# Source of the router logits for the Vector engine's top-2 selection (`best`, `which`) in the hand-synchronised decoder kernel

A Trainium2 kernel in raw Bass, reviewed for correctness before it was run.

## The reference

~~~python
import numpy as np
import jax
import jax.numpy as jnp
def _softmax(x, axis=-1):
    return jax.nn.softmax(x, axis=axis)
def _gelu(x):
    return jax.nn.gelu(x, approximate=True)
def _silu(x):
    return jax.nn.silu(x)
def _sigmoid(x):
    return jax.nn.sigmoid(x)
def _layernorm(x, axis=-1, eps=1e-05):
    m = jnp.mean(x, axis=axis, keepdims=True)
    v = jnp.var(x, axis=axis, keepdims=True)
    return (x - m) / jnp.sqrt(v + eps)
def _scatter_add(tgt, idx, src, axis=0):
    return tgt.at[idx].add(src)
def _segment_sum(src, seg, n):
    return jax.ops.segment_sum(src, seg, n)
kernel_name = 'mk_decoder_postln_d1_seqx_r8_bbde1d'
def setup_inputs(seed: int=0):
    np.random.seed(seed)
    _w = jnp.asarray
    def _rec_inputs():
        import jax
        import jax.numpy as jnp
        _rk = jax.random.key(seed)
        x = -0.0002928 + 1 * jax.random.normal(jax.random.fold_in(_rk, 1), (32, 128, 128), jnp.float32)
        _lenS = 128 - jax.random.randint(jax.random.fold_in(_rk, 7), (32,), 0, max(1, 128 // 4) + 1, jnp.int32)
        _lenS2 = 128 - jax.random.randint(jax.random.fold_in(_rk, 8), (32,), 0, max(1, 128 // 4) + 1, jnp.int32)
        _ctx_1024P = jax.random.normal(jax.random.fold_in(_rk, 11), (32, 16, 128), jnp.float32)
        _ctx_1024c = jax.random.dirichlet(jax.random.fold_in(_rk, 511), 0.3 * jnp.ones((16,), jnp.float32), (32, 128))
        _ctx_1024t = jnp.einsum('bsk,bkd->bsd', _ctx_1024c, _ctx_1024P)
        _ctx_1024t = _ctx_1024t * jax.lax.rsqrt(jnp.mean(jnp.square(_ctx_1024t)) + 1e-12) * 0.953939
        ctx_1024 = -1.39393e-06 + 0.999914 * (_ctx_1024t + 0.3 * jax.random.normal(jax.random.fold_in(_rk, 611), (32, 128, 128), jnp.float32))
        _validS = jnp.arange(128)[None, :] < _lenS[:, None]
        _validS2 = jnp.arange(128)[None, :] < _lenS2[:, None]
        _causal = jnp.tril(jnp.ones((128, 128), dtype=bool))
        mask_BxS2_if1 = jnp.where(jnp.ones((32, 128), dtype=bool), 1, 0).astype(jnp.int32)
        return (x, ctx_1024, mask_BxS2_if1)
    x, ctx_1024, mask_BxS2_if1 = _rec_inputs()
    def _L0_attn_setup():
        import jax, jax.numpy as jnp
        import numpy as np
        B_, L_, DIM_, DIN_, N_, DTR_, DCONV_ = (2, 256, 128, 256, 16, 64, 4)
        def _ssm_scan(deltaA, deltaB_u):
            def combine(e1, e2):
                a1, b1 = e1
                a2, b2 = e2
                return (a2 * a1, a2 * b1 + b2)
            _, hs = jax.lax.associative_scan(combine, (deltaA, deltaB_u), axis=1)
            return hs
        key = jax.random.key(seed)
        ks = jax.random.split(key, 7)
        s = 0.02
        inp = {'x': jax.random.normal(ks[0], (B_, L_, DIM_), dtype=jnp.float32), 'W_in': jax.random.normal(ks[1], (DIM_, 2 * DIN_), dtype=jnp.float32) * s, 'conv_w': jax.random.normal(ks[2], (DIN_, 1, DCONV_), dtype=jnp.float32) * s, 'conv_b': jnp.zeros((DIN_,), dtype=jnp.float32), 'W_x': jax.random.normal(ks[3], (DIN_, DTR_ + 2 * N_), dtype=jnp.float32) * s, 'W_dt': jax.random.normal(ks[4], (DTR_, DIN_), dtype=jnp.float32) * s, 'b_dt': jnp.zeros((DIN_,), dtype=jnp.float32), 'W_out': jax.random.normal(ks[5], (DIN_, DIM_), dtype=jnp.float32) * s, 'A_log': jnp.log(jnp.broadcast_to(jnp.arange(1, N_ + 1, dtype=jnp.float32), (DIN_, N_))), 'D': jnp.ones((DIN_,), dtype=jnp.float32)}
        return inp
    _L0_attn_all = _L0_attn_setup()
    _L0_attn_in = {k: v for k, v in _L0_attn_all.items() if k in ('W_in', 'conv_w', 'conv_b', 'W_x', 'W_dt', 'b_dt', 'W_out', 'A_log', 'D')}
    del _L0_attn_all
    def _L0_xattn_setup():
        import jax, jax.numpy as jnp
        import numpy as np
        D_MODEL = 128
        N_HEADS = 16
        HEAD_DIM = D_MODEL // N_HEADS
        ROPE_BASE = 10000.0
        def apply_rope(x):
            b, s, h, d = x.shape
            h_half = d // 2
            theta = 1.0 / ROPE_BASE ** (jnp.arange(0, d, 2, dtype=jnp.float32) / d)
            idx_theta = jnp.arange(s, dtype=jnp.float32)[:, None] * theta[None, :]
            cos = jnp.cos(idx_theta)[None, :, None, :]
            sin = jnp.sin(idx_theta)[None, :, None, :]
            xs = x.reshape(b, s, h, h_half, 2)
            x0, x1 = (xs[..., 0], xs[..., 1])
            out = jnp.stack((x0 * cos - x1 * sin, x1 * cos + x0 * sin), axis=-1)
            return out.reshape(b, s, h, d)
        key = jax.random.key(seed)
        ks = jax.random.split(key, 8)
        B, S, D = (2, 256, D_MODEL)
        scale = 0.02
        return {'Q': jax.random.normal(ks[0], (B, S, D), dtype=jnp.float32), 'K': jax.random.normal(ks[1], (B, S, D), dtype=jnp.float32), 'V': jax.random.normal(ks[2], (B, S, D), dtype=jnp.float32), 'attention_mask': jnp.ones((B, S), dtype=jnp.int32), 'Wq': jax.random.normal(ks[3], (D, D), dtype=jnp.float32) * scale, 'Wk': jax.random.normal(ks[4], (D, D), dtype=jnp.float32) * scale, 'Wv': jax.random.normal(ks[5], (D, D), dtype=jnp.float32) * scale, 'Wo': jax.random.normal(ks[6], (D, D), dtype=jnp.float32) * scale, 'bo': jax.random.normal(ks[7], (D,), dtype=jnp.float32) * scale}
    _L0_xattn_all = _L0_xattn_setup()
    _L0_xattn_in = {k: v for k, v in _L0_xattn_all.items() if k in ('Wq', 'Wk', 'Wv', 'Wo', 'bo')}
    del _L0_xattn_all
    def _L0_ffn_setup():
        import jax, jax.numpy as jnp
        import numpy as np
        JITTER_EPS = 0.01
        def phi_routing(logits, jitter_eps=JITTER_EPS):
            m, sel = jax.lax.top_k(logits, 2)
            T, E = logits.shape
            m1 = m[:, :1]
            factor1 = jnp.maximum(jnp.abs(logits), m1)
            mask1 = (m1 - logits) / factor1 > 2.0 * jitter_eps
            p1 = jax.nn.softmax(jnp.where(mask1, -jnp.inf, logits), axis=-1)
            mult1 = jnp.take_along_axis(p1, sel[:, :1], axis=-1)
            m2 = m[:, 1:2]
            factor2 = jnp.maximum(jnp.abs(logits), m2)
            mask2 = (m2 - logits) / factor2 > 2.0 * jitter_eps
            drop_top1 = jnp.arange(E)[None, :] == sel[:, :1]
            p2 = jax.nn.softmax(jnp.where(mask2 | drop_top1, -jnp.inf, logits), axis=-1)
            mult2 = jnp.take_along_axis(p2, sel[:, 1:2], axis=-1)
            return (jnp.concatenate([mult1, mult2], axis=-1), sel)
        key = jax.random.key(seed)
        k = jax.random.split(key, 5)
        B, S, H, F, E = (1, 64, 128, 512, 8)
        return {'hidden_states': jax.random.normal(k[0], (B, S, H), jnp.float32), 'gate_w': jax.random.normal(k[1], (E, H), jnp.float32) * 0.02, 'w1': jax.random.normal(k[2], (E, F, H), jnp.float32) * 0.02, 'w2': jax.random.normal(k[3], (E, H, F), jnp.float32) * 0.02, 'w3': jax.random.normal(k[4], (E, F, H), jnp.float32) * 0.02}
    _L0_ffn_all = _L0_ffn_setup()
    _L0_ffn_in = {k: v for k, v in _L0_ffn_all.items() if k in ('gate_w', 'w1', 'w2', 'w3')}
    del _L0_ffn_all
    return {'x': x, 'ctx_1024': ctx_1024, 'mask_BxS2_if1': mask_BxS2_if1, 'L0_attn_W_in': _L0_attn_in['W_in'], 'L0_attn_conv_w': _L0_attn_in['conv_w'], 'L0_attn_conv_b': _L0_attn_in['conv_b'], 'L0_attn_W_x': _L0_attn_in['W_x'], 'L0_attn_W_dt': _L0_attn_in['W_dt'], 'L0_attn_b_dt': _L0_attn_in['b_dt'], 'L0_attn_W_out': _L0_attn_in['W_out'], 'L0_attn_A_log': _L0_attn_in['A_log'], 'L0_attn_D': _L0_attn_in['D'], 'L0_xattn_Wq': _L0_xattn_in['Wq'], 'L0_xattn_Wk': _L0_xattn_in['Wk'], 'L0_xattn_Wv': _L0_xattn_in['Wv'], 'L0_xattn_Wo': _L0_xattn_in['Wo'], 'L0_xattn_bo': _L0_xattn_in['bo'], 'L0_ffn_gate_w': _L0_ffn_in['gate_w'], 'L0_ffn_w1': _L0_ffn_in['w1'], 'L0_ffn_w2': _L0_ffn_in['w2'], 'L0_ffn_w3': _L0_ffn_in['w3']}
def reference(x, ctx_1024, mask_BxS2_if1, L0_attn_W_in, L0_attn_conv_w, L0_attn_conv_b, L0_attn_W_x, L0_attn_W_dt, L0_attn_b_dt, L0_attn_W_out, L0_attn_A_log, L0_attn_D, L0_xattn_Wq, L0_xattn_Wk, L0_xattn_Wv, L0_xattn_Wo, L0_xattn_bo, L0_ffn_gate_w, L0_ffn_w1, L0_ffn_w2, L0_ffn_w3):
    import jax
    import jax.numpy as jnp
    def _L0_attn_ref(x, W_in, conv_w, conv_b, W_x, W_dt, b_dt, W_out, A_log, D):
        import jax, jax.numpy as jnp
        import numpy as np
        B_, L_, DIM_, DIN_, N_, DTR_, DCONV_ = (2, 256, 128, 256, 16, 64, 4)
        def _ssm_scan(deltaA, deltaB_u):
            def combine(e1, e2):
                a1, b1 = e1
                a2, b2 = e2
                return (a2 * a1, a2 * b1 + b2)
            _, hs = jax.lax.associative_scan(combine, (deltaA, deltaB_u), axis=1)
            return hs
        b, l, dim = x.shape
        d_in, n = A_log.shape
        dt_rank = W_dt.shape[0]
        d_conv = conv_w.shape[-1]
        xr = x @ W_in
        xs, res = (xr[..., :d_in], xr[..., d_in:])
        xc = jax.lax.conv_general_dilated(xs.transpose(0, 2, 1), conv_w, (1,), [(d_conv - 1, 0)], dimension_numbers=('NCH', 'OIH', 'NCH'), feature_group_count=d_in) + conv_b[None, :, None]
        u = jax.nn.silu(xc.transpose(0, 2, 1))
        x_dbl = u @ W_x
        delta = jax.nn.softplus(x_dbl[..., :dt_rank] @ W_dt + b_dt)
        Bm = x_dbl[..., dt_rank:dt_rank + n]
        Cm = x_dbl[..., dt_rank + n:]
        A = -jnp.exp(A_log)
        deltaA = jnp.exp(delta[..., None] * A)
        deltaB_u = delta[..., None] * Bm[:, :, None, :] * u[..., None]
        hs = _ssm_scan(deltaA, deltaB_u)
        y = jnp.einsum('bldn,bln->bld', hs, Cm) + u * D
        y = y * jax.nn.silu(res)
        return y @ W_out
    def _L0_xattn_ref(Q, K, V, attention_mask, Wq, Wk, Wv, Wo, bo):
        import jax, jax.numpy as jnp
        import numpy as np
        D_MODEL = 128
        N_HEADS = 16
        HEAD_DIM = D_MODEL // N_HEADS
        ROPE_BASE = 10000.0
        def apply_rope(x):
            b, s, h, d = x.shape
            h_half = d // 2
            theta = 1.0 / ROPE_BASE ** (jnp.arange(0, d, 2, dtype=jnp.float32) / d)
            idx_theta = jnp.arange(s, dtype=jnp.float32)[:, None] * theta[None, :]
            cos = jnp.cos(idx_theta)[None, :, None, :]
            sin = jnp.sin(idx_theta)[None, :, None, :]
            xs = x.reshape(b, s, h, h_half, 2)
            x0, x1 = (xs[..., 0], xs[..., 1])
            out = jnp.stack((x0 * cos - x1 * sin, x1 * cos + x0 * sin), axis=-1)
            return out.reshape(b, s, h, d)
        b, s, d = Q.shape
        q = (Q @ Wq.T).reshape(b, s, N_HEADS, HEAD_DIM)
        k = (K @ Wk.T).reshape(b, s, N_HEADS, HEAD_DIM)
        v = (V @ Wv.T).reshape(b, s, N_HEADS, HEAD_DIM)
        q = apply_rope(q)
        k = apply_rope(k)
        scores = jnp.einsum('bnhd,bmhd->bhnm', q, k) / jnp.sqrt(jnp.float32(HEAD_DIM))
        pad = (attention_mask != 0)[:, None, None, :]
        scores = jnp.where(pad, scores, -jnp.inf)
        causal = jnp.tril(jnp.ones((s, s), dtype=bool))[None, None]
        scores = jnp.where(causal, scores, -jnp.inf)
        attn = jax.nn.softmax(scores, axis=-1)
        out = jnp.einsum('bhnm,bmhd->bnhd', attn, v).reshape(b, s, d)
        return out @ Wo.T + bo
    def _L0_ffn_ref(hidden_states, gate_w, w1, w2, w3):
        import jax, jax.numpy as jnp
        import numpy as np
        JITTER_EPS = 0.01
        def phi_routing(logits, jitter_eps=JITTER_EPS):
            m, sel = jax.lax.top_k(logits, 2)
            T, E = logits.shape
            m1 = m[:, :1]
            factor1 = jnp.maximum(jnp.abs(logits), m1)
            mask1 = (m1 - logits) / factor1 > 2.0 * jitter_eps
            p1 = jax.nn.softmax(jnp.where(mask1, -jnp.inf, logits), axis=-1)
            mult1 = jnp.take_along_axis(p1, sel[:, :1], axis=-1)
            m2 = m[:, 1:2]
            factor2 = jnp.maximum(jnp.abs(logits), m2)
            mask2 = (m2 - logits) / factor2 > 2.0 * jitter_eps
            drop_top1 = jnp.arange(E)[None, :] == sel[:, :1]
            p2 = jax.nn.softmax(jnp.where(mask2 | drop_top1, -jnp.inf, logits), axis=-1)
            mult2 = jnp.take_along_axis(p2, sel[:, 1:2], axis=-1)
            return (jnp.concatenate([mult1, mult2], axis=-1), sel)
        B, S, H = hidden_states.shape
        E = w1.shape[0]
        x = hidden_states.reshape(-1, H)
        logits = x @ gate_w.T
        routing_weights, selected = phi_routing(logits)
        T = x.shape[0]
        wte = jnp.zeros((T, E), x.dtype).at[jnp.arange(T)[:, None], selected].add(routing_weights)
        out = jnp.zeros_like(x)
        for e in range(E):
            h = jax.nn.silu(x @ w1[e].T) * (x @ w3[e].T)
            out = out + wte[:, e:e + 1] * (h @ w2[e].T)
        return out.reshape(B, S, H)
    x = _layernorm(x + _L0_attn_ref(x, L0_attn_W_in, L0_attn_conv_w, L0_attn_conv_b, L0_attn_W_x, L0_attn_W_dt, L0_attn_b_dt, L0_attn_W_out, L0_attn_A_log, L0_attn_D), axis=-1)
    x = _layernorm(x + _L0_xattn_ref(x, ctx_1024, ctx_1024, mask_BxS2_if1, L0_xattn_Wq, L0_xattn_Wk, L0_xattn_Wv, L0_xattn_Wo, L0_xattn_bo), axis=-1)
    x = _layernorm(x + _L0_ffn_ref(x, L0_ffn_gate_w, L0_ffn_w1, L0_ffn_w2, L0_ffn_w3), axis=-1)
    return x
_drawn_inputs = setup_inputs
def setup_inputs(seed=0):
    import zlib
    import numpy as np
    out = dict(_drawn_inputs(seed))
    spreads = {'L0_attn_conv_b': (0.0, 0.8), 'L0_attn_b_dt': (0.0, 0.8), 'L0_attn_D': (1.0, 0.6)}
    factors = {'L0_attn_W_in': 8.0,
     'L0_attn_conv_w': 8.0,
     'L0_attn_W_x': 8.0,
     'L0_attn_W_dt': 8.0,
     'L0_attn_W_out': 8.0,
     'L0_attn_A_log': 8.0,
     'L0_xattn_Wq': 8.0,
     'L0_xattn_Wk': 8.0,
     'L0_xattn_bo': 2.673,
     'L0_ffn_gate_w': 3.985,
     'L0_ffn_w1': 3.483,
     'L0_ffn_w2': 3.47,
     'L0_ffn_w3': 3.468}
    for name, (base, spread) in spreads.items():
        noise = np.random.default_rng([zlib.crc32(name.encode()), seed]).standard_normal(out[name].shape)
        drawn = base * np.exp(spread * noise) if base else spread * noise
        out[name] = jnp.asarray(drawn.astype(out[name].dtype))
    for name, factor in factors.items():
        out[name] = (out[name] * factor).astype(out[name].dtype)
    return out
~~~

## The kernel before

This version failed with a data race:

~~~text
PsumBankConflict: PSUM bank conflict (core 0): Activation READ(bank1) and the earlier DVE READ(bank1) both use PSUM bank 1, partitions 0-31, and nothing orders them: the earlier instruction is DVE instruction #142 and engine Activation is only synchronized with DVE instructions through #136. Two engines may not access one 2048-byte PSUM bank within the same 32-partition quadrant at the same time, reads included and whether or not their bytes overlap (here partitions 0-127 on DVE and 0-127 on Activation): the bank is one single-ported RAM per partition and the hardware does not arbitrate. On trn2 the NEFF runs to completion and NRT reports TRAINIUM_NC_ERROR_TYPE_PSUM_COLLISION (NRT_EXEC_COMPLETED_WITH_ERR, code 1004), a colliding read can return corrupted data and a colliding Activation or DVE write is mostly dropped; measured for every pairing of a PE write, an Activation read or write and a DVE read or write in one block, clean across quadrants and across banks. Order the two with a semaphore wait, or put them on different banks. (neuron-cc's scheduler fences such pairs, in a pass concourse does not run; Tile serializes the accesses to each PSUM bank.)
Prior Instruction I-4300 : DVE Max out=[dt.float32@m8_all_set+24:[[256, 128], [1, 8]]] in=[dt.float32@bank1_set+24:[[512, 128], [1, 8]]]  update:S[route]++1
[cut]
~~~

Parts that the change does not touch are left out, as marked.

~~~python
import concourse.bass as bass
from concourse import mybir
from contextlib import ExitStack
F32 = mybir.dt.float32
BF16 = mybir.dt.bfloat16
I32 = mybir.dt.int32
U32 = mybir.dt.uint32
ALU = mybir.AluOpType
ACT = mybir.ActivationFunctionType
AX = mybir.AxisListType
P = 128
B, L, D = 32, 128, 128
S = 4
G = B // S
T = S * L
DIN, NST, DTR, KCONV = 256, 16, 64, 4
H, HD = 16, 8
E, F = 8, 512
FC = F // P
STRIDE = B * L + P
NT = (2 * B * L + E * (P - 1)) // P + 1
NT += -NT % 8
ROW = D + 2
EPS = 1e-5
NEG = -1e30
RESET = 1e25
def build(nc, a, out):
    ctx = ExitStack()
    with ctx:
        def sb(name, shape, dt=F32):
            return ctx.enter_context(nc.sbuf_tensor(name, shape, dt))
        def sem(name):
            return ctx.enter_context(nc.semaphore(name))
# ... lines 34 to 123 left out
        x2_all = sb("x2_all", [P, B, ROW])
        lg_all = sb("lg_all", [P, B, E])
        m8_all = sb("m8_all", [P, B, 8])
        i8 = sb("i8", [P, S, 8], U32)
        idxf = sb("idxf", [P, S, 2])
        oh_all = sb("oh_all", [P, B, 2, E])
# ... lines 130 to 177 left out
        bank = [ctx.enter_context(nc.psum_tensor(f"bank{i}", [P, 512], F32)) for i in (0, 1, 2, 3)]
        y_ps = ctx.enter_context(nc.psum_tensor("y_ps", [P, 2, 512], F32))
        bank = [b[:, :] for b in bank] + [y_ps[:, 0], y_ps[:, 1]]
        bank += [ctx.enter_context(nc.psum_tensor(f"bank{i}", [P, 512], F32))[:, :] for i in (6, 7)]
        xg = nc.dram_tensor("xg", (E * STRIDE + P, ROW), F32, kind="Internal").ap()
        y2 = nc.dram_tensor("y2", (2 * B * L + (NT + 1) * P, D), F32, kind="Internal").ap()
# ... lines 184 to 189 left out
        pad_sb mask_sb s_ps s_neg p_sb rden_sb rden_wide_sb pT_ps pT_sb pTd_sb pv_ps rdenT_ps rdenT_sb aoT_sb wo_ps
        ln2_stat ln2_var ln2_log ln2_rstd x2_sb x2T_ps x2T_sb lg_ps lg_sb route rank_ps pos_sb row_sb scat
        tail tail_store table_sb table_link gap_sb gexp_sb gate_link
        xs_load0 xs_load1 xs_load2 xs_load3 xsT_ps xsT_sb up_ps silu_sb gate_sb gT_ps gT_sb y_ps_s y_sb place_sb dest_sb y_out0 y_out1 y_out2 y_out3
# ... lines 194 to 200 left out
        W_LOADS, W_LATER = [], []
# ... lines 202 to 223 left out
        NW, NL = len(W_LOADS), len(W_LATER)
# ... lines 225 to 425 left out
        def _(act):
            A = nc.scalar.activation
# ... lines 428 to 530 left out
            def logits_out(w):
                at(act, "lg_ps", w + 1)
                A(lg_all[:, S * w:S * w + S, :], bank[1][:, 0:S * E].rearrange("p (s e) -> p s e", s=S), ACT.Copy).then_inc(s["lg_sb"], 1)
            for c in range(2):
                x_in(c)
# ... lines 536 to 574 left out
                    if c is not None:
                        if n == 2:
                            x_in(c)
                        if n == 5:
                            conv_out(c, 0)
                        if n == 9:
                            conv_out(c, 1)
                        if n == 11:
                            res_out(c, 0)
                    if e is not None:
                        if n == 7:
                            bc_hi(e)
                        if n == 10:
                            dtl_out(e)
                        if n in (12, 13):
                            step_parts(e, n - 12)
                        if n == 14:
                            step_exp(e, 1)
                            step_log(e)
                    if n == 14:
                        if c is not None:
                            res_out(c, 1)
                        c_in(m)
                if c is not None:
                    silus((c,))
                g = m
                ln_scale1(g, 0)
                own_k(g, 0)
                own_k(g, 1)
                ln_scale1(g, 1)
                x1_in(g, 0)
                own_k(g, 2)
                x1_in(g, 1)
                own_k(g, 3)
                exps(g, 0, 0)
                v_out(g)
                exps(g, 0, 1)
                for t in range(S):
                    if t:
                        rdenT_out(g, t - 1)
                    pT_out(g, t, 0)
                    if t + 1 < S:
                        exps(g, t + 1, 0)
                    pT_out(g, t, 2)
                    if t + 1 < S:
                        exps(g, t + 1, 1)
                if e is not None:
                    b_out(e, 0)
                    decay(e, 0, 0)
                rdenT_out(g, S - 1)
                if e is not None:
                    decay(e, 0, 1)
                    b_out(e, 1)
                    b_out(e, 2)
                else:
                    ln_scale2(g)
                    x2_in(g)
                    logits_out(g)
            def x_out(j, b):
                act.wait_ge(s["xsT_ps"], 1 + j + 1)
                A(xsT[:, b, :], bank[7][:, b * P:(b + 1) * P], ACT.Copy).then_inc(s["xsT_sb"], 1)
            def silu(j, b):
                act.wait_ge(s["up_ps"], 1 + 2 * j + 1)
                A(sl[:, b, :], bank[b], ACT.Silu).then_inc(s["silu_sb"], 1)
            nc.scalar.preload_act_table_set("silu_and_others")
            x_out(0, 0)
            x_out(1, 1)
            silu(0, 0)
            act.wait_ge(s["up_ps"], 1 + 2)
            x_out(2, 0)
            silu(1, 1)
            with act.Fori(0, NT // 2) as it:
                for b in range(2):
                    j = it * 2 + b
                    act.wait_ge(s["gT_ps"], j + 1)
                    A(gT[:, b], bank[4 + b].rearrange("p (c n) -> p c n", c=FC), ACT.Copy).then_inc(s["gT_sb"], 1)
                    x_out(j + 3, 1 - b)
                    silu(j + 2, b)
            nc.scalar.preload_act_table_set("natural_log_exp_and_others")
            act.wait_ge(s["gap_sb"], 1)
            A(gexp, gap, ACT.Exp, scale=-1.0).then_inc(s["gexp_sb"], 1)
            with act.Fori(0, G // 2) as it:
                for b in range(2):
                    g = 2 * it + b
                    act.wait_ge(s["f_var"], g + 1)
                    A(flnv, fmv[:, b, :, 1], ACT.Ln, bias=eps_col[:, :]).then_inc(s["f_log"], 1)
                    act.wait_ge(s["f_log"], g + 1)
                    A(frstd[:, b, :], flnv, ACT.Exp, scale=-0.5).then_inc(s["f_rstd"], 1)
                    act.wait_ge(s["f_rstd"], g + 1)
        @block.vector
        def _(dve):
            v_ = nc.vector
            TT = v_.tensor_tensor
            early(dve, "acc_s gate_sb y_sb")
            dve.wait_ge(s["pool_const"], 20)
            v_.tensor_copy(identb[:, :], ident[:, :]).then_inc(s["dve_const"], 1)
            v_.tensor_reduce(out=hot[:, :], in_=ident[:, :].rearrange("p (h d) -> p h d", h=H), axis=AX.X, op=ALU.add).then_inc(s["dve_const"], 1)
            v_.tensor_reduce(out=sel32[:, :], in_=ident[0:96, 0:96].rearrange("p (r j) -> p j r", r=3), axis=AX.X, op=ALU.add).then_inc(s["dve_const"], 1)
            dve.wait_ge(s["dve_const"], 3)
            v_.tensor_reduce(out=own[:, :], in_=hot[:, :].rearrange("p (c j) -> p j c", c=4), axis=AX.X, op=ALU.add).then_inc(s["dve_const"], 1)
            v_.tensor_copy(sel[:, :, :], sel32[:, :].unsqueeze(2).broadcast_to((96, 2 * NST, P))).then_inc(s["dve_const"], 1)
            dve.wait_ge(s["w_load"], 16 * NW)
            TT(w_conv[:, :, :], conv_taps, w_in[:, 0:DIN].unsqueeze(1).broadcast_to((P, KCONV, DIN)), ALU.mult).then_inc(s["dve_const"], 1)
            for h in range(2):
                last = v_.tensor_scalar(d_diag[:, h, :], ident[:, :], d_col[:, h:h + 1], None, ALU.mult)
            last.then_inc(s["dve_const"], 1)
            dve.wait_ge(s["act_const"], 1)
            v_.tensor_scalar(a_neg[:, :, :], a_neg[:, :, :], -1.0, None, ALU.mult).then_inc(s["dve_const"], 1)
            dve.wait_ge(s["dve_const"], 8)
            def bc_residue(m):
                at(dve, "bc_hi", m + 1)
                TT(bc_rest, bank[1][0:96, :], bc3[:, m % 2, :], ALU.subtract).then_inc(s["bc_res1"], 1)
            def states(m, n, h):
                at(dve, "a_ps", 2 * (NST * m + n) + h + 1)
                at(dve, "bu_sb", NST * m + n + 1)
                if n == 2:
                    at(dve, "pv_ps", S * m)
                v_.tensor_tensor_scan(hst[:, n % 3, h, :], bank[6 + h], bu[:, n % 3, h, :], 0.0, ALU.mult, ALU.add).then_inc(s["h_sb"], 1)
            def times_c(m, n):
                at(dve, "h_sb", 2 * (NST * m + n) + 2)
                at(dve, "c_ps", NST * m + n + 1)
                at(dve, "y_sum", 17 * m + n - 2)
                TT(hc[:, n % 3], hst[:, n % 3], bank[2].unsqueeze(1).broadcast_to((P, 2, T)), ALU.mult).then_inc(s["hc_sb"], 1)
            def times_last_c(m, h):
                at(dve, "h_sb", 2 * (NST * m + NST - 1) + h + 1)
                at(dve, "c_ps", NST * m + NST)
                at(dve, "y_sum", 17 * m + NST - 3)
                TT(hc[:, (NST - 1) % 3, h], hst[:, (NST - 1) % 3, h], bank[2], ALU.mult).then_inc(s["hc_sb"], 1)
            def rope_k(g, i):
                at(dve, "k_ps", 2 * g + i + 1)
                TT(rotk[:, i, :].rearrange("p (s t) -> p s t", s=S), bank[(1, 3)[i]].rearrange("p (s t) -> p s t", s=S),
                   rope[:, 2 + i, :].unsqueeze(1).broadcast_to((P, S, L)), ALU.mult).then_inc(s["rotk_sb"], 1)
            def gated(g, h):
                at(dve, "y_sum", 17 * g + 15 + h + 1)
                TT(sres[:, g % 3, h], y_ps[:, h], sres[:, g % 3, h], ALU.mult).then_inc(s["yg_sb"], 1)
            def first_stats(g, r):
                at(dve, "o_ps", 2 * g + r + 1)
                for i in range(2):
                    end = v_.bn_stats(stats1[:, 2 * r + i, :], bank[6 + r][:, i * D:(i + 1) * D])
                end.then_inc(s["ln1_stat"], 1)
            def first_spread(g, r):
                at(dve, "ln1_stat", 2 * g + r + 1)
                for i in range(2):
                    end = v_.bn_aggr(mv1[:, 2 * r + i, :], stats1[:, 2 * r + i, :])
                end.then_inc(s["ln1_var"], 1)
            def first_norm(g, r):
                at(dve, "ln1_rstd", 2 * g + r + 1)
                if r == 0:
                    at(dve, "x1b_sb", g)
                for i in range(2):
                    t = 2 * r + i
                    v_.tensor_scalar(x1[:, t, :], bank[6 + r][:, i * D:(i + 1) * D], mv1[:, t, 0:1], rstd1[:, t:t + 1], ALU.subtract,
                                     ALU.mult).then_inc(s["x1_sb"], 1)
            def rope_q(g, r):
                for i in range(2):
                    at(dve, "q_ps", 4 * g + 2 * r + i + 1)
                    TT(rotq[:, i, toks[r]].rearrange("p (s t) -> p s t", s=2), bank[4 + 2 * r + i][:, 0:2 * L].rearrange("p (s t) -> p s t", s=2),
                       rope[:, i, :].unsqueeze(1).broadcast_to((P, 2, L)), ALU.mult).then_inc(s["rotq_sb"], 1)
            def add_q(g, r):
                at(dve, "rotq_sb", 4 * g + 2 * r + 2)
                TT(qk[:, 0, toks[r]], rotq[:, 0, toks[r]], rotq[:, 1, toks[r]], ALU.add).then_inc(s["q_sb"], 1)
            def maxima(g, t, k):
                for c in (2 * k, 2 * k + 1):
                    at(dve, "s_ps", 16 * g + 4 * t + c + 1)
                    v_.tensor_reduce(out=nmax[:, t % 2, 4 * c:4 * c + 4], in_=bank[2 + c].rearrange("p (j m) -> p j m", j=4), axis=AX.X,
                                     op=ALU.max, negate=True).then_inc(s["s_neg"], 1)
            def inverses(g, t):
                at(dve, "p_sb", 16 * g + 4 * t + 4)
                v_.reciprocal(rden[:, t % 2, :], den[:, t % 2, :]).then_inc(s["rden_sb"], 1)
            def widen(g, t):
                at(dve, "rden_sb", S * g + t + 1)
                TT(rden_wide[:, t % 2, :].rearrange("p (h d) -> p h d", h=H), rden[:, t % 2, :].unsqueeze(2).broadcast_to((P, H, HD)),
                   one_col[:, :].unsqueeze(2).broadcast_to((P, H, HD)), ALU.mult).then_inc(s["rden_wide_sb"], 1)
            def pT_out(g, t, c):
                at(dve, "pT_ps", 16 * g + 4 * t + c + 1)
                at(dve, "pv_ps", S * g + t)
                v_.tensor_copy(pT_half[c // 2][:, 1], bank[7].rearrange("p (j q) -> p j q", j=4)).then_inc(s["pTd_sb"], 1)
            def normed(g, t):
                at(dve, "pv_ps", S * g + t + 1)
                at(dve, "rdenT_sb", S * g + t + 1)
                TT(aoT[:, t * L:(t + 1) * L], bank[t % 2][:, 0:L], rdenT[:, t % 2], ALU.mult).then_inc(s["aoT_sb"], 1)
            def second_stats(w, ts):
                at(dve, "wo_ps", 2 * w + (2 if S - 1 in ts else 1))
                for t in ts:
                    end = v_.bn_stats(stats2[:, t, :], bank[2 if t == S - 1 else 3][:, t * D:(t + 1) * D])
                end.then_inc(s["ln2_stat"], 1)
            def second_spread(w):
                at(dve, "ln2_stat", 2 * w + 2)
                for t in range(S):
                    end = v_.bn_aggr(mv2[:, t, :], stats2[:, t, :])
                end.then_inc(s["ln2_var"], 1)
            def second_norm(w):
                at(dve, "ln2_rstd", w + 1)
                for t in range(S):
                    v_.tensor_scalar(x2_all[:, w * S + t, 0:D], bank[2 if t == S - 1 else 3][:, t * D:(t + 1) * D], mv2[:, t, 0:1],
                                     rstd2[:, t:t + 1], ALU.subtract, ALU.mult).then_inc(s["x2_sb"], 1)
            LINKS, CHOSEN, RANKED = 9, 5, 7
            def step(w, c, ins):
                ins.then_inc(s["route"], 1)
            def best(w):
                at(dve, "lg_ps", w + 1)
                for t in range(S):
                    end = v_.max(m8_all[:, w * S + t, :], bank[1][:, t * E:(t + 1) * E])
                step(w, 1, end)
            def which(w):
                at(dve, "route", LINKS * w + 1)
                for t in range(S):
                    end = v_.max_index(i8[:, t, :], m8_all[:, w * S + t, :], bank[1][:, t * E:(t + 1) * E])
                step(w, 2, end)
            def cast(w):
                at(dve, "route", LINKS * w + 2)
                step(w, 3, v_.tensor_copy(idxf[:, :, :], i8[:, :, 0:2]))
            def mark(w):
                b = slice(w * S, w * S + S)
                at(dve, "route", LINKS * w + 3)
                step(w, 4, TT(oh_all[:, b, :, :], iota8[:, :].unsqueeze(1).unsqueeze(1).broadcast_to((P, S, 2, E)),
                              idxf[:, :, :].unsqueeze(3).broadcast_to((P, S, 2, E)), ALU.is_equal))
                v_.tensor_copy(x2_all[:, b, D + 1], idxf[:, :, 1]).then_inc(s["row_sb"], 1)
            def both(w):
                b = slice(w * S, w * S + S)
                at(dve, "route", LINKS * w + 4)
                step(w, 5, TT(ohb[:, :, :], oh_all[:, b, 0, :], oh_all[:, b, 1, :], ALU.add))
            def ranked(w):
                rk = bank[1][:, 2 * S * E:(3 * S + 1) * E].rearrange("p (s e) -> p s e", e=E)
                at(dve, "rank_ps", w + 1)
                step(w, 6, TT(rank[:, :, :], rk[:, 0:S, :], base[:, :].unsqueeze(1).broadcast_to((P, S, E)), ALU.add))
                step(w, 7, TT(base[:, :], base[:, :], rk[:, S, :], ALU.add))
            def spots(w):
                b = slice(w * S, w * S + S)
                at(dve, "route", LINKS * w + 6)
                step(w, 8, TT(prk[:, :, :, :], rank[:, :, :].unsqueeze(2).broadcast_to((P, S, 2, E)), oh_all[:, b, :, :], ALU.mult))
            def spot_sum(w):
                at(dve, "route", LINKS * w + 8)
                step(w, 9, v_.tensor_reduce(out=posf[:, :, :], in_=prk[:, :, :, :], axis=AX.X, op=ALU.add))
            def spots_out(w):
                at(dve, "route", LINKS * w + 9)
                at(dve, "scat", w * 2 * S * 16)
                v_.tensor_copy(pos[:, :, :], posf[:, :, :]).then_inc(s["pos_sb"], 1)
            bc_residue(0)
            at(dve, "w_later", 16 * NL)
            for m in range(G):
                w, e, c = parts(m)
                g = m
                for n in range(NST):
                    states(m, n, 0)
                    if n == 0 and w is not None:
                        second_stats(w, range(S - 1))
                        normed(w, S - 1)
                    if n == 1 and w is not None:
                        second_norm(w)
                    if n >= 2:
                        times_c(m, n - 1)
                    if w is not None:
                        if n == 3:
                            which(w)
                        if n == 4:
                            mark(w)
                        if n == 6:
                            spots(w)
                        if n == 7:
                            spots_out(w)
                    states(m, n, 1)
                    if n == 0 and w is not None:
                        second_stats(w, range(S - 1, S))
                        second_spread(w)
                    if n == 1:
                        times_c(m, 0)
                    if w is not None:
                        if n == 2:
                            best(w)
                        if n == 3:
                            cast(w)
                        if n == 4:
                            both(w)
                        if n == 5:
                            ranked(w)
                        if n == 6:
                            spot_sum(w)
                    if n == 8 and e is not None:
                        bc_residue(e)
                times_last_c(g, 0)
                times_last_c(g, 1)
                rope_k(g, 0)
                gated(g, 0)
                gated(g, 1)
                rope_k(g, 1)
                for r in range(2):
                    first_stats(g, r)
                    first_spread(g, r)
                for r in range(2):
                    first_norm(g, r)
                for r in range(2):
                    rope_q(g, r)
                    add_q(g, r)
                for k in range(2):
                    maxima(g, 0, k)
                for t in range(S):
                    inverses(g, t)
                    if t + 1 < S:
                        maxima(g, t + 1, 0)
                    widen(g, t)
                    if t:
                        normed(g, t - 1)
                    pT_out(g, t, 1)
                    if t + 1 < S:
                        maxima(g, t + 1, 1)
                    pT_out(g, t, 3)
            w = G - 1
            second_stats(w, range(S - 1))
            normed(w, S - 1)
            second_stats(w, range(S - 1, S))
            second_spread(w)
            second_norm(w)
            best(w)
            which(w)
            cast(w)
            mark(w)
            both(w)
            ranked(w)
            spots(w)
            spot_sum(w)
            spots_out(w)
            v_.tensor_copy(tail_i[:, :], base[:, :]).then_inc(s["tail"], 1)
            k = [0]
            def tlink(ins):
                k[0] += 1
                ins.then_inc(s["table_link"], 1)
                dve.wait_ge(s["table_link"], k[0])
            N2 = NT + 8
            tlink(TT(cnt[:, :], base[:, :], erow[:, :], ALU.subtract))
            tlink(TT(full[:, :, :], cnt[:, :].unsqueeze(2).broadcast_to((P, E, B)), k128[:, :].unsqueeze(1).broadcast_to((P, E, B)), ALU.is_gt))
            tlink(v_.tensor_reduce(out=ntile[:, :], in_=full[:, :, :], axis=AX.X, op=ALU.add))
            tlink(v_.tensor_tensor_scan(cum[:, :], ones8[:, :], ntile[:, :], 0.0, ALU.mult, ALU.add))
            tlink(TT(ind[:, :, :], jrow[:, :].unsqueeze(2).broadcast_to((P, N2, E)), cum[:, :].unsqueeze(1).broadcast_to((P, N2, E)), ALU.is_ge))
            tlink(v_.tensor_reduce(out=t_e[:, :], in_=ind[:, :, :], axis=AX.X, op=ALU.add))
            tlink(v_.tensor_scalar(jump[:, :], ntile[:, :], float(-P), float(STRIDE), ALU.mult, ALU.add))
            tlink(TT(wsum[:, :, :], ind[:, :, :], jump[:, :].unsqueeze(1).broadcast_to((P, N2, E)), ALU.mult))
            tlink(v_.tensor_reduce(out=t_row[:, :], in_=wsum[:, :, :], axis=AX.X, op=ALU.add))
            tlink(v_.tensor_scalar(j128[:, :], jrow[:, :], float(P), None, ALU.mult))
            tlink(TT(t_row[:, :], t_row[:, :], j128[:, :], ALU.add))
            tlink(v_.tensor_scalar(t_row[:, :], t_row[:, :], float(E * STRIDE), None, ALU.min))
            tlink(v_.tensor_scalar(t_e[:, :], t_e[:, :], float(E - 1), None, ALU.min))
            tlink(v_.tensor_copy(table[:, 0, :], t_e[:, :]))
            v_.tensor_copy(table[:, 1, :], t_row[:, :]).then_inc(s["table_sb"], 1)
            def gate(j, b):
                dve.wait_ge(s["up_ps"], 1 + 2 * j + 2)
                dve.wait_ge(s["silu_sb"], j + 1)
                TT(gg[:, b, :], sl[:, b, :], bank[2 + b], ALU.mult).then_inc(s["gate_sb"], 1)
            def destinations(j, load, turn, slot):
                dve.wait_ge(s[f"xs_load{load}"], turn * 16 + 16)
                second = xs[:, load, D + 1:D + 2]
                v_.tensor_scalar(spare[:, slot:slot + 1], second, 0.0, j128[:, bass.ds(j, 1)], ALU.is_lt, ALU.mult)
                v_.scalar_tensor_tensor(place[:, slot:slot + 1], second, t_e[:, bass.ds(j, 1)], xs[:, load, D:D + 1],
                                        ALU.is_equal, ALU.add).then_inc(s["place_sb"], 1)
                dve.wait_ge(s["place_sb"], j + 1)
                TT(dest[:, slot:slot + 1], spare[:, slot:slot + 1], place[:, slot:slot + 1], ALU.add).then_inc(s["dest_sb"], 1)
            mm = m8_all[:, :, 0:2].unsqueeze(3).broadcast_to((P, B, 2, E))
            lg2 = lg_all[:, :, :].unsqueeze(2).broadcast_to((P, B, 2, E))
            def gate_gaps(b):
                if b == 1:
                    at(dve, "lg_sb", G)
                    TT(gap, mm, lg2, ALU.subtract).then_inc(s["gap_sb"], 1)
                if b == 2:
                    v_.scalar_tensor_tensor(lab, lg_all[:, :, :], -1.0, lg_all[:, :, :], ALU.mult, ALU.max).then_inc(s["gate_link"], 1)
                if b == 3:
                    dve.wait_ge(s["gate_link"], 1)
                    TT(fac, lab.unsqueeze(2).broadcast_to((P, B, 2, E)), mm, ALU.max).then_inc(s["gate_link"], 1)
                if b == 4:
                    dve.wait_ge(s["gate_link"], 2)
                    v_.tensor_scalar(fac, fac, 0.02, None, ALU.mult).then_inc(s["gate_link"], 1)
                if b == 5:
                    dve.wait_ge(s["gate_link"], 3)
                    dve.wait_ge(s["gap_sb"], 1)
                    TT(keep, fac, gap, ALU.is_ge).then_inc(s["gate_link"], 1)
                if b == 6:
                    dve.wait_ge(s["gate_link"], 4)
                    TT(keep[:, :, 1, :], keep[:, :, 1, :], oh_all[:, :, 0, :], ALU.is_gt).then_inc(s["gate_link"], 1)
            def eight_tiles(it):
                for b in range(8):
                    j = it * 8 + b
                    gate(j + 2, b % 2)
                    dve.wait_ge(s["y_ps_s"], j + 1)
                    if not (isinstance(it, int) and b < 4):
                        dve.wait_ge(s[f"y_out{b % 4}"], (2 * it + b // 4) * 16)
                    v_.tensor_copy(ys[:, b % 4, :], bank[6][:, b % 2 * P:(b % 2 + 1) * P]).then_inc(s["y_sb"], 1)
                    destinations(j + 3, (b + 3) % 4, 2 * it + (b + 3) // 4, (b + 3) % 8)
                    if isinstance(it, int):
                        gate_gaps(b)
            for j in range(3):
                destinations(j, j, 0, j)
            gate(0, 0)
            gate(1, 1)
            eight_tiles(0)
            with dve.Fori(1, NT // 8) as it:
                eight_tiles(it)
            dve.wait_ge(s["gate_link"], 5)
            dve.wait_ge(s["gexp_sb"], 1)
            v_.tensor_scalar(gexp, gexp, 1.0, None, ALU.min).then_inc(s["gate_link"], 1)
            dve.wait_ge(s["gate_link"], 6)
            TT(gexp, gexp, keep, ALU.mult).then_inc(s["gate_link"], 1)
            dve.wait_ge(s["gate_link"], 7)
            v_.tensor_reduce(out=gsum[:, :, :], in_=gexp, axis=AX.X, op=ALU.add).then_inc(s["gate_link"], 1)
            dve.wait_ge(s["gate_link"], 8)
            v_.reciprocal(gates_all[:, :, :], gsum[:, :, :]).then_inc(s["gate_link"], 1)
            dve.wait_ge(s["gate_link"], 9)
            def combine(g, load, turn):
                b = load % 2
                dve.wait_ge(s[f"yk_load{load}"], (turn + 1) * 16)
# ... lines 983 to 991 left out
                for t in range(S):
                    end = v_.bn_stats(fstats[:, b, t, :], acc[b][:, t, :])
                end.then_inc(s["f_stat"], 1)
                dve.wait_ge(s["f_stat"], g + 1)
                plain(dve)
                for t in range(S):
                    end = v_.bn_aggr(fmv[:, b, t, :], fstats[:, b, t, :])
                end.then_inc(s["f_var"], 1)
            def last_norm(g, b, turn):
                dve.wait_ge(s["f_rstd"], g + 1)
# ... lines 1002 to 1015 left out
        def _(pe):
            MM = nc.tensor.matmul
            TR = nc.tensor.transpose
# ... lines 1019 to 1203 left out
            def logits(w):
                at(pe, "x2T_sb", w + 1)
                for t in range(S):
                    last = MM(bank[1][:, t * E:(t + 1) * E], x2T[:, t * L:(t + 1) * L], gate_wT[:, :], start=True, stop=True)
                last.then_inc(s["lg_ps"], 1)
            def ranks(w):
                at(pe, "route", 9 * w + 5)
                at(pe, "lg_sb", w + 1)
                for t in range(S + 1):
                    o = bank[1][:, (2 * S + t) * E:(2 * S + t + 1) * E]
# ... lines 1214 to 1358 left out
def kernel(**inputs):
# ... lines 1360 to 1370 left out
    cos = np.repeat(np.tile(np.cos(ang).T, (H, 1)), 2, axis=0)
    sin = np.repeat(np.tile(np.sin(ang).T, (H, 1)), 2, axis=0)
# ... lines 1373 to 1387 left out
    aps = {k: nc.dram_tensor(f"in_{k}", v.shape, mb.dt.from_np(v.dtype), kind="ExternalInput").ap() for k, v in arrays.items()}
    o = nc.dram_tensor("out_0", (B, L, D), mb.dt.float32, kind="ExternalOutput").ap()
# ... lines 1390 to 1393 left out
~~~

## The change

The Scalar engine already copies each group's router logits from PSUM bank 1 into the SBUF tensor `lg_all`. The change lets the Vector engine take its top-8 values and their indices from that copy instead of reading the bank itself. `best` therefore waits for the copy's semaphore `lg_sb` rather than for the matmul's `lg_ps`. Bank 1 then has the Scalar engine as its only reader of logits, which removes the unordered pair of reads.

~~~diff
--- before.py
+++ after.py
@@ -771,16 +771,16 @@
             LINKS, CHOSEN, RANKED = 9, 5, 7
             def step(w, c, ins):
                 ins.then_inc(s["route"], 1)
             def best(w):
-                at(dve, "lg_ps", w + 1)
-                for t in range(S):
-                    end = v_.max(m8_all[:, w * S + t, :], bank[1][:, t * E:(t + 1) * E])
+                at(dve, "lg_sb", w + 1)
+                for t in range(S):
+                    end = v_.max(m8_all[:, w * S + t, :], lg_all[:, w * S + t, :])
                 step(w, 1, end)
             def which(w):
                 at(dve, "route", LINKS * w + 1)
                 for t in range(S):
-                    end = v_.max_index(i8[:, t, :], m8_all[:, w * S + t, :], bank[1][:, t * E:(t + 1) * E])
+                    end = v_.max_index(i8[:, t, :], m8_all[:, w * S + t, :], lg_all[:, w * S + t, :])
                 step(w, 2, end)
             def cast(w):
                 at(dve, "route", LINKS * w + 2)
                 step(w, 3, v_.tensor_copy(idxf[:, :, :], i8[:, :, 0:2]))
~~~

## The check

The check is the build for the chip, then a run in the instruction-level simulator with its race detector on. The run must end, and the outputs must be finite and agree with the reference within bounds. The ways it can end:

A. it passes
B. a data race: two accesses to the same memory (SBUF, PSUM or DRAM) that nothing orders, a PSUM bank conflict among them
C. a semaphore race: a wait that different increments can meet, or an increment or clear that is not ordered with a wait and can change what the wait sees
D. deadlock or hang: instructions wait on each other for ever, whether the build finds the cycle, the simulator stops, or the run times out
E. NaN or inf turns up in an output or on the way
F. wrong values: finite, but they differ from the reference by more than the check allows
G. a read of memory that was never written or still holds another tile's data, or an access out of bounds
H. the build refuses the kernel: no space, an operand or instruction that the hardware rules do not allow, or a check of the builder such as low-precision accumulation
I. the chip stops the program with an error

## The review, before the run

**The reported pair.** The old `best` and `logits_out` both waited only for `lg_ps`, then read bank 1 from two engines. The PSUM page of the Trainium skill says two engines may not touch one bank and quadrant together, reads included. Now `best` waits `at(dve, "lg_sb", w + 1)` and reads `lg_all[:, w * S + t, :]`. `which` reads the same SBUF slice. Neither touches bank 1, so both sides of that conflict are closed. `which` needed the edit too and got it.

**Data ordering into SBUF.** The writer is `A(lg_all[:, S * w:S * w + S, :], ...).then_inc(s["lg_sb"], 1)`, one increment per group. The waits are w + 1 for w = 0..7. `best(w)` reads slots 4w..4w+3, exactly those that copy wrote. `which` follows through `route` ≥ 9w + 1, on the same engine after `best`. Later copies write other slices, so no slot is reused. Only `logits_out` is shown incrementing `lg_sb`.

**Losing the direct `lg_ps` wait.** `logits_out` itself waits `at(act, "lg_ps", w + 1)`, so `lg_sb` implies the matmuls are done.

**Next writer of bank 1.** `ranks` waits for `route` ≥ 9w + 5 and `lg_sb` ≥ w + 1. That covers the ACT read and all DVE routing steps up to `both`. `ranked` reads the bank after `rank_ps`, so it is ordered after `logits_out` through PE. Earlier, `normed(w, 3)` reads bank 1, but `logits` comes later through `aoT_sb`, `wo_ps`, `x2_sb` and `x2T_sb`.

**Deadlock.** This is the new risk: DVE now stalls at n == 2 for an ACT instruction whose call site in the loop is not shown. The old message helps. The reported instruction #142 reads at +24 and writes `m8_all` +24, so it is t = 3 of `best(0)`; the four maxima are about #139–142. The ACT read was synchronised with DVE only through #136, transitive waits through PE included.

The ACT read must be `logits_out`, since any new content in bank 1 would first need a PE write. So neither `logits_out(0)` nor the PE work before it needs `best` or anything after it, and the new edge closes no cycle. The schedule is the same for later groups, with fewer parts near the end.

For w = 7, ACT runs `ln_scale2`, `x2_in`, `logits_out` after its attention work. DVE runs `second_norm` before `best`. That order is acyclic too.

**Later wait on `lg_sb`.** `gate_gaps` asks `at(dve, "lg_sb", G)`. After `best(7)` the value 8 has already been seen, so the wait is met whether or not the helper emits it.

**Operands.** Each `max` still sees [128, 8] fp32 with E = 8. `max_index` has two SBUF inputs, both starting at partition 0, so the quadrant rule is met. The largest index is 7·4 + 3 = 31, inside B = 32.

**Numerics.** `ACT.Copy` from fp32 PSUM to an fp32 tensor keeps the values, and `max` and `max_index` read the same copy, so the index search meets the same bits. The gate arithmetic already mixed `m8_all` with `lg_all`; now both come from one source. `exp(-gap)` is capped at 1 and masked by `keep`, and the selected entry contributes 1, so the reciprocal's denominator is at least 1.

**Other routing buffers.** `idxf`, `i8`, `oh_all` and `rank` are chained by `route`, nine increments per group against offsets 1 to 9. `ohb` is rewritten only after DVE has waited on the previous group's `rank_ps`. `pos` waits for `scat`.

**Least trust.** The earlier run stopped in the second loop trip, so the remaining trips, the scatter, the expert phase and the final combine were not exercised by it. Within that, the later reuse of bank 1 by `bc_hi(e)` after `ranked(w)` depends on a PE wait that is not shown. A second bank conflict there would be the likeliest failure.

Chances: A 0.74, B 0.11, C 0.02, D 0.04, E 0.01, F 0.04, G 0.02, H 0.01, I 0.01.

Forecast: A.

## The result

The version failed with a data race.

~~~text
RaceCondition: Single-core race (core 0)
WRITE(base) without proper synchronization with prior op READ(base) which is DVE instruction #160, but this WRITE is only synchronized with DVE instructions through #158.
Prior Instruction I-4344 : DVE TensorTensor wait:S[rank_ps]>=1 out=[dt.float32@rank_set:[[32, 128], [1, 32]]] in=[dt.float32@bank1_set+64:[[512, 128], [1, 32]], dt.float32@base_set:[[8, 128], [0, 4], [1, 8]]] op=AluOpType.add  update:S[route]++1
Current Instruction I-4345 : DVE TensorTensor out=[dt.float32@base_set:[[8, 128], [1, 8]]] in=[dt.float32@base_set:[[8, 128], [1, 8]], dt.float32@bank1_set+96:[[512, 128], [1, 8]]] op=AluOpType.add  update:S[route]++1
~~~

## The repair

A later version passed the same check. Against the failing version:

~~~diff
--- before.py
+++ after.py
@@ -792,22 +792,22 @@
                 v_.tensor_copy(x2_all[:, b, D + 1], idxf[:, :, 1]).then_inc(s["row_sb"], 1)
             def both(w):
                 b = slice(w * S, w * S + S)
                 at(dve, "route", LINKS * w + 4)
                 step(w, 5, TT(ohb[:, :, :], oh_all[:, b, 0, :], oh_all[:, b, 1, :], ALU.add))
             def ranked(w):
                 rk = bank[1][:, 2 * S * E:(3 * S + 1) * E].rearrange("p (s e) -> p s e", e=E)
                 at(dve, "rank_ps", w + 1)
                 step(w, 6, TT(rank[:, :, :], rk[:, 0:S, :], base[:, :].unsqueeze(1).broadcast_to((P, S, E)), ALU.add))
-                step(w, 7, TT(base[:, :], base[:, :], rk[:, S, :], ALU.add))
             def spots(w):
                 b = slice(w * S, w * S + S)
                 at(dve, "route", LINKS * w + 6)
+                step(w, 7, TT(base[:, :], base[:, :], bank[1][:, (3 * S) * E:(3 * S + 1) * E], ALU.add))
                 step(w, 8, TT(prk[:, :, :, :], rank[:, :, :].unsqueeze(2).broadcast_to((P, S, 2, E)), oh_all[:, b, :, :], ALU.mult))
             def spot_sum(w):
                 at(dve, "route", LINKS * w + 8)
                 step(w, 9, v_.tensor_reduce(out=posf[:, :, :], in_=prk[:, :, :, :], axis=AX.X, op=ALU.add))
             def spots_out(w):
                 at(dve, "route", LINKS * w + 9)
                 at(dve, "scat", w * 2 * S * 16)
                 v_.tensor_copy(pos[:, :, :], posf[:, :, :]).then_inc(s["pos_sb"], 1)
             bc_residue(0)
~~~

## Which parts matter

Each of these was run through the same check:

- only the part of the repair at lines 801 to 801 (from `step(w, 7, TT(base[:, :], base[:, :], rk[:, S, :], ALU.add))`) of the failing version: deadlocked ("DeadlockException: Deadlock detected! / simulate(): machine quiescent with 20 timeline(s) still parked — deadlock: /   core 0 I-1863: parked on SemWait { wait: SyncWait { sync_type: semaphore, id: 140, ant_name: Some("h_sb"), wait_mode: sem_ge_imm, wait_value: Some(47), wait_reg: None }, receive_overhead_ns: 8 }")
- only the part of the repair at lines 805 to 805 (from `step(w, 8, TT(prk[:, :, :, :], rank[:, :, :].unsqueeze(2).broadcast_to`) of the failing version: failed with a data race, as before

## Why

**The fault.** `ranked` issues two Vector instructions on `base` with nothing between them. The first reads `base`: `step(w, 6, TT(rank[:, :, :], rk[:, 0:S, :], base[:, :]...))`. The second overwrites it: `step(w, 7, TT(base[:, :], base[:, :], rk[:, S, :], ALU.add))`. The only wait in the function, `at(dve, "rank_ps", w + 1)`, stands before both. Step 6 does increment `route`, but no wait for that value stands before step 7 in `ranked`. This is a write after a read on one engine, and the checker does not take program order on that engine as ordering.

**How the message arises.** The prior instruction carries `wait:S[rank_ps]>=1`, so w = 0. The current instruction shows no wait at all.

The earlier message put #142 at the last `max` of `best(0)`, which is called at n == 2. Counting Vector instructions from there:
- n == 3: scan 143, `times_c` 144, four `max_index` 145–148, scan 149, `cast` 150.
- n == 4: scan 151, `times_c` 152, the two of `mark` 153–154, scan 155, `both` 156.
- n == 5: scan 157, `times_c` 158, scan 159, the rank add 160, the `base` add 161.

So #160 is the read of `base`, as the message says. The known synchronisation stops at #158, the `times_c` of that step. Which wait carried it that far is not settled by the printed lines.

**Relation to the change.** The edit to `best` and `which` did not touch these lines. The two adds stand the same in the version before. That version stopped on the bank conflict with #142, eighteen Vector instructions before #160, so this race was not reported. The new run got past the old bank conflict and met the next fault.

**The repair.** Step 7 moves into `spots`, after `at(dve, "route", LINKS * w + 6)`. Through `both`, five steps of group w have incremented `route`. The value 9w + 6 is reached only when step 6 completes, so the read of `base` is over before the overwrite is issued. That is real ordering by a completion semaphore, a cure and not a silencing.

The operand is the same: `rk[:, S, :]` starts at 64 + 4·8 = 96, and `(3 * S) * E` is 96. For w below 7, `base` is next read in `ranked(w + 1)`, after `rank_ps`; after group 7 the Vector engine reads it in the tail, behind the wait of `spots_out`. PE's `ranks(w + 1)` waits for `route` ≥ 9(w + 1) + 5, past step 7. The step keeps its place as seventh, so the later counts stand.

**Both halves are needed.** With only the deletion, group 0 makes seven increments before `spot_sum`: steps 1 to 6 and step 8. `spot_sum(0)` waits for 8. The next increment by `step` is step 9, which stands behind that same wait. In code order the wait comes after `states(1, 6, 1)`, when `h_sb` has 32 + 14 = 46 increments. The 47th belongs to `states(1, 7, 0)`, which stands after `spot_sum(0)` on the Vector engine. That matches the printed waiter for 47. Which engine that waiter is does not show.

With only the insertion, the adjacent pair in `ranked` remains, and the same race is reported.

A wait `at(dve, "route", LINKS * w + 6)` placed between the two adds in `ranked` should order them as well (not run).

## On a chip

Harm on a chip is not established. The VectorE page of the Trainium skill measures stale data for a same-engine read after an unwaited write, but this is a write after a read, which that page does not measure. If the second add's write did overtake the first add's read, ranks and so scatter positions could be wrong.

## The review in hindsight

The gap is at "`idxf`, `i8`, `oh_all` and `rank` are chained by `route`, nine increments per group against offsets 1 to 9." For the four buffers it names no fault was reported, but it left `base` off the list. There is no wait for offset 6 between steps 6 and 7. `ranked` is printed in full: one wait, then a read of `base`, then a write of `base`. Reading those lines for `base` would have shown the pair before any run. Where the review names `ranked`, it asks about bank 1.

The review also noted that "The earlier run stopped in the second loop trip," but took the unexercised part to begin with "the remaining trips." The rest of that same trip was unproven too, and the first of the racing pair, #160, came eighteen Vector instructions after #142. Its 0.11 for B pointed at a bank 1 conflict with `bc_hi(e)`, not at `base`.

Its analysis of the change itself held: the old conflict did go away, the new wait did not deadlock, and its placing of #142 at the last maximum of `best(0)` agrees with the new message.

## What to carry to other kernels

When a change removes the fault that stopped the last run, treat every instruction after that stop as unchecked, including the rest of the same loop trip and lines the change does not touch. In hand-synchronised code, take each pair of neighbouring instructions on one engine and ask whether the second writes what the first reads; an increment on the first does not by itself hold back the second, so look for the wait, direct or through another engine, that stands before the second. When moving or deleting a counted step, recount the semaphore: dropping one increment here left `spot_sum` waiting for 8 with 7.
